# A change to a kernel

A Trainium2 kernel in Tile for eight cores. Each change is traced through the code before it is run; then its result is given, and at the end why.

## The inputs

From the reference program:

~~~python
kernel_name = 'mk_decoder_preln_d1_seqx_r2_7c1945'
~~~

The reference program's inputs, by name, type and shape, before any split over the cores:

~~~text
x: bfloat16 [4, 1024, 512]
ctx_768: bfloat16 [4, 1024, 384]
L0_attn_Wa: bfloat16 [512, 16]
L0_attn_ba: bfloat16 [16]
L0_attn_We: bfloat16 [512, 16]
L0_attn_be: bfloat16 [16]
L0_attn_Wi: bfloat16 [512, 512]
L0_attn_Wo: bfloat16 [512, 512]
L0_attn_Wv: bfloat16 [512, 512]
L0_attn_Wout: bfloat16 [512, 512]
L0_attn_chi: bfloat16 [16]
L0_attn_beta_p: bfloat16 [16]
L0_attn_iv_p: bfloat16 [16]
L0_attn_ov_p: bfloat16 [16]
L0_xattn_Wq: bfloat16 [512, 512]
L0_xattn_bq: bfloat16 [512]
L0_xattn_Wk: bfloat16 [384, 512]
L0_xattn_bk: bfloat16 [512]
L0_xattn_Wv: bfloat16 [384, 512]
L0_xattn_bv: bfloat16 [512]
L0_xattn_Wo: bfloat16 [512, 512]
L0_xattn_bo: bfloat16 [512]
L0_ffn_Win: bfloat16 [512, 64]
L0_ffn_bin_: bfloat16 [64]
L0_ffn_W1: bfloat16 [64, 16]
L0_ffn_b1: bfloat16 [64, 16]
L0_ffn_W2: bfloat16 [64, 16]
L0_ffn_b2: bfloat16 [64]
L0_ffn_Wout: bfloat16 [64, 512]
L0_ffn_bout: bfloat16 [512]
~~~

## The kernel

This version passes the check below.

~~~python
import collections
import contextlib
import math
import ml_dtypes
import numpy as np
from concourse import bass, mybir
from concourse.masks import make_identity
from concourse.replica_groups import get_hbm_peer
BF = mybir.dt.bfloat16
F32 = mybir.dt.float32
AF = mybir.ActivationFunctionType
ALU = mybir.AluOpType
P = 128
NQ = 256
SCALE = 1.0 / math.sqrt(32.0)
EPS = 1e-5
def input_shard_spec():
    return {}
def _const_block():
    c = np.zeros((P, P + P + 512), np.float32)
    for p in range(P):
        h, s, d = p // 32, (p % 32) // 16, p % 16
        q = h * 32 + (1 - s) * 16 + d
        c[q, p] = 1.0 if s == 0 else -1.0
        c[p, P + (p % 64)] = 1.0
    for h in range(16):
        for d in range(512):
            c[h, 2 * P + d] = 1.0 if d // 32 == h else 0.0
    return c
def kernel(tc, ins, outs):
    nc = tc.nc
    out = outs[0]
    xf = ins["x"][:, :, :].rearrange("b t d -> (b t) d")
    cf = ins["ctx_768"][:, :, :].rearrange("b t d -> (b t) d")
    of = out[:, :, :].rearrange("b t d -> (b t) d")
    with contextlib.ExitStack() as es:
        cst = es.enter_context(tc.sbuf_pool(name="cst", bufs=1))
        wrk = es.enter_context(tc.sbuf_pool(name="wrk", bufs=2))
        pp = es.enter_context(tc.sbuf_pool(name="pp", bufs=14))
        att = es.enter_context(tc.sbuf_pool(name="att", bufs=2))
        ps = es.enter_context(tc.psum_pool(name="ps", bufs=3))
        pao = ps
        pg = es.enter_context(tc.psum_pool(name="pg", bufs=2))
        def gt(dtype=F32):
            if dtype == BF:
                return pg.tile([P, 1024], BF, name="g", tag="g")
            return pg.tile([P, 512], F32, name="g", tag="g")
        mhalf = cst.tile([P, 8], F32, name="mhalf")
        hpi = cst.tile([P, 2], F32, name="hpi")
        ident = cst.tile([P, P], BF, name="ident")
        prm = cst.tile([16, 4], BF, name="prm")
        sel = cst.tile([16, 512], BF, name="sel")
        con = cst.tile([P, 2 * P], BF, name="con")
        cblk = _const_block().astype(ml_dtypes.bfloat16)
        ctab = nc.inline_tensor(np.ascontiguousarray(cblk[:, 0:2 * P]), name="ctab")
        stab = nc.inline_tensor(np.ascontiguousarray(cblk[0:16, 2 * P:]), name="stab")
        perm = con[:, 0:P]
        i2 = con[:, P:2 * P]
        x = cst.tile([P, 4, 512], BF, name="x")
        xnT = cst.tile([P, 4, 512], BF, name="xnT")
        w1big = cst.tile([P, 4, 4, 512], BF, name="w1big", tag="tC")
        wk1, wq1, wv1 = w1big[:, 0], w1big[:, 1], w1big[:, 2]
        wae = cst.tile([P, 4, 32], BF, name="wae")
        aeb = cst.tile([P, 32], BF, name="aeb")
        ctx = cst.tile([P, 4, 384], BF, name="ctx")
        colf = cst.tile([P, 3, 4], F32, name="colf")
        colb = cst.tile([P, 3, 4], BF, name="colb")
        bo_row = cst.tile([P, 512], BF, name="bo_row")
        def wv(k):
            return ins[k][:, :].rearrange("(c p) n -> p c n", p=P)
        def wload(ap, n, name, c=4, tag=None):
            t = cst.tile([P, c, n], BF, name=name, tag=tag or name)
            nc.sync.dma_start(out=t[:], in_=ap)
            return t
        nc.gpsimd.memset(mhalf[:], -0.5)
        nc.gpsimd.memset(hpi[:, 0:1], math.pi / 2)
        nc.gpsimd.memset(hpi[:, 1:2], 0.0)
        pid = nc.sync.partition_id()
        own = pid * 512
        nc.scalar.dma_start(out=wk1[:, :, 0:256], in_=wv("L0_attn_Wo")[:, :, 0:256])
        for i, k in enumerate(("L0_attn_beta_p", "L0_attn_iv_p", "L0_attn_ov_p", "L0_attn_chi")):
            nc.gpsimd.dma_start(out=prm[:, i:i + 1], in_=ins[k][:].unsqueeze(1))
        nc.gpsimd.dma_start(out=sel[:], in_=stab[:, :])
        make_identity(nc, ident[:])
        xv = xf[bass.ds(own, 512), :].rearrange("(p t) d -> p t d", t=4)
        nc.sync.dma_start(out=x[:, 0, :], in_=xv[:, 0, :])
        nc.sync.dma_start(out=x[:, 1, :], in_=xv[:, 1, :])
        nc.sync.dma_start(out=wq1[:, :, 0:256], in_=wv("L0_attn_Wi")[:, :, 0:256])
        nc.sync.dma_start(out=x[:, 2:4, :], in_=xv[:, 2:4, :])
        nc.sync.dma_start(out=wae[:, :, 0:16], in_=wv("L0_attn_Wa"))
        nc.sync.dma_start(out=wae[:, :, 16:32], in_=wv("L0_attn_We"))
        nc.sync.dma_start(out=aeb[:, 0:16], in_=ins["L0_attn_ba"][:].partition_broadcast(P))
        nc.sync.dma_start(out=aeb[:, 16:32], in_=ins["L0_attn_be"][:].partition_broadcast(P))
        nc.sync.dma_start(out=wk1[:, :, 256:512], in_=wv("L0_attn_Wo")[:, :, 256:512])
        nc.sync.dma_start(out=wq1[:, :, 256:512], in_=wv("L0_attn_Wi")[:, :, 256:512])
        nc.sync.dma_start(out=wv1, in_=wv("L0_attn_Wv"))
        nc.sync.dma_start(out=con[:], in_=ctab[:, :])
        wo1 = wload(wv("L0_attn_Wout"), 512, "wo1", tag="tD")
        nc.sync.dma_start(out=ctx[:], in_=cf[bass.ds(own, 512), :].rearrange("(p t) d -> p t d", t=4))
        wk2 = wload(wv("L0_xattn_Wk"), 512, "wk2", c=3)
        wq2 = wload(wv("L0_xattn_Wq"), 512, "wq2")
        wo2 = wload(wv("L0_xattn_Wo"), 512, "wo2")
        wv2 = wload(wv("L0_xattn_Wv"), 512, "wv2", c=3)
        for i, k in enumerate(("L0_xattn_bq", "L0_xattn_bk", "L0_xattn_bv")):
            nc.sync.dma_start(out=colb[:, i, :], in_=ins[k][:].rearrange("(c p) -> p c", p=P))
        nc.sync.dma_start(out=bo_row[:], in_=ins["L0_xattn_bo"][:].partition_broadcast(P))
        KW = 2048
        VW = 4 * 16 * 34
        kv = {}
        for lay in (1, 2):
            for side in ("o", "p"):
                tags = {"1o": "tA", "1p": "tB"}
                kb = cst.tile([P, KW + VW], BF, name=f"kv{lay}{side}", tag=tags.get(f"{lay}{side}", f"kv{lay}{side}"))
                kv[lay, side] = (kb, kb[:, 0:KW].rearrange("p (c t) -> p c t", c=4),
                                 kb[:, KW:KW + VW].rearrange("p (t h k) -> p t h k", t=4, h=16))
        kt1, v1 = kv[1, "o"][1:]
        kt2, v2 = kv[2, "o"][1:]
        qt1 = cst.tile([P, 4, 512], BF, name="qt1")
        qt2 = cst.tile([P, 4, 512], BF, name="qt2")
        ctT = cst.tile([P, 3, 512], BF, name="ctT")
        gae = cst.tile([P, 4, 32], F32, name="gae")
        u8 = cst.tile([P, 4, 16], F32, name="u8")
        ex = cst.tile([P, 4, 16], F32, name="ex")
        x1b = cst.tile([P, 4, 512], F32, name="x1b", tag="x1b")
        x2 = x1b
        wo1r = cst.tile([P, 4, 512], BF, name="wo1r")
        bo_bc = cst.tile([P, 512], F32, name="bo_bc")
        zall = cst.tile([P, 128], F32, name="zall")
        th = cst.tile([P, 4, 4], F32, name="th")
        sc = cst.tile([P, 2, 4], F32, name="sc")
        sg = cst.tile([P, 2, 4], F32, name="sg")
        ff = cst.tile([P, 4], F32, name="ff")
        cc = cst.tile([P, 2, 4], F32, name="cc")
        xn1 = [wrk.tile([P, 2, 512], BF, name="xn", tag="xn") for _ in range(2)]
        w1f = cst.tile([P, 3, 8], F32, name="w1f")
        nb1 = cst.tile([P, 8], F32, name="nb1")
        binf = cst.tile([P, 1], F32, name="binf")
        dg = cst.tile([P, 8, P], BF, name="dg")
        gb = cst.tile([P, 1], F32, name="gb")
        wff = cst.tile([P, 4, P], BF, name="wff")
        wfo = cst.tile([P, 512], BF, name="wfo")
        binc = cst.tile([P, 1], BF, name="binc")
        w1c = cst.tile([P, 3, 8], BF, name="w1c")
        wb = cst.tile([64, 2, 16], BF, name="wb")
        b2c = cst.tile([64, 1], BF, name="b2c")
        wbp = cst.tile([64, 16], F32, name="wbp")
        class LN:
            def __init__(self, n):
                self.st = wrk.tile([P, n, 6], F32, name=f"st{n}", tag=f"st{n}")
                self.mv = wrk.tile([P, n, 2], F32, name=f"mv{n}", tag=f"mv{n}")
                self.rs = wrk.tile([P, n], F32, name=f"rs{n}", tag=f"rs{n}")
            def stats(self, i, s):
                nc.vector.bn_stats(self.st[:, i, :], s)
                nc.vector.bn_aggr(self.mv[:, i, :], self.st[:, i, :])
            def pow(self, a, b):
                nc.gpsimd.tensor_scalar(self.rs[:, a:b], self.mv[:, a:b, 1], EPS, None, op0=ALU.add)
                nc.gpsimd.tensor_tensor(self.rs[:, a:b], self.rs[:, a:b], mhalf[:, 0:b - a], op=ALU.pow)
            def apply(self, i, s, d):
                nc.vector.tensor_scalar(d, s, self.mv[:, i, 0:1], self.rs[:, i:i + 1],
                                        op0=ALU.subtract, op1=ALU.mult)
        def transpose(src, dst, ncol, copy):
            g = gt(BF)
            for c in range(ncol):
                nc.tensor.transpose(g[:, c * P:(c + 1) * P], src[:, c * P:(c + 1) * P], ident[:])
            copy(dst, g[:, 0:ncol * P].rearrange("p (c t) -> p c t", t=P))
        def proj(w, srcT, nch, g, off, n):
            pt = gt()
            for c in range(nch):
                nc.tensor.matmul(pt[:, 0:n], w[:, c, g * P:(g + 1) * P], srcT[:, c, off:off + n],
                                 start=(c == 0), stop=(c == nch - 1))
            return pt
        lnx = LN(4)
        def st1(t):
            lnx.stats(t, x[:, t, :])
        def ap1(t):
            lnx.apply(t, x[:, t, :], xn1[(t // 2) % 2][:, t % 2, :])
        def tr1(t, copy=nc.vector.tensor_copy):
            transpose(xn1[(t // 2) % 2][:, t % 2, :], xnT[:, :, t * P:(t + 1) * P], 4, copy)
        def emit_ae(j=0):
            pae = gt()
            pv = pae[:, 0:128].rearrange("p (t k) -> p t k", t=4)
            for i in range(4):
                t = 4 * j + i
                for c in range(4):
                    nc.tensor.matmul(pv[:, i, :], xnT[:, c, t * P:(t + 1) * P], wae[:, c, :],
                                     start=(c == 0), stop=(c == 3))
            sl = slice(4 * j, 4 * j + 4)
            nc.vector.tensor_tensor(gae[:, sl, :], pv, aeb[:].unsqueeze(1).to_broadcast([P, 4, 32]), op=ALU.add)
            nc.scalar.activation(gae[:, sl, :], gae[:, sl, :], AF.Exp, scale=-1.0)
        def emit_ae2(j=0):
            sl = slice(4 * j, 4 * j + 4)
            nc.vector.tensor_scalar(gae[:, sl, :], gae[:, sl, :], 1.0, None, op0=ALU.add)
            if j == 0:
                nc.vector.tensor_scalar(u8[:], gae[:, 0:4, 0:16], 1e-8, None, op0=ALU.mult)
            nc.vector.reciprocal(ex[:, sl, :], gae[:, sl, 16:32])
            nc.vector.tensor_copy(v1[:, sl, :, 32], ex[:, sl, :])
        def emit_k1(g, off, n):
            pt = proj(wk1, xnT, 4, g, off, n)
            nc.vector.tensor_copy(kt1[:, g, off:off + n], pt[:, 0:n])
        def emit_q1(g, off, n, copy=nc.vector.tensor_copy):
            pt = proj(wq1, xnT, 4, g, off, n)
            copy(qt1[:, g, off:off + n], pt[:, 0:n])
        def emit_v1(t):
            pt = gt()
            for c in range(4):
                nc.tensor.matmul(pt[:], xnT[:, c, t * P:(t + 1) * P], wv1[:, c, :], start=(c == 0), stop=(c == 3))
            nc.vector.tensor_tensor(v1[:, t, :, 0:32], pt[:].rearrange("p (h d) -> p h d", d=32),
                                    ex[:, t, :].unsqueeze(2).to_broadcast([P, 16, 32]), op=ALU.mult)
        def emit_coef():
            nc.gpsimd.tensor_scalar(sg[:], th[:, :, 1:3].rearrange("p c k -> p k c"), 0.5, 0.5, op0=ALU.mult, op1=ALU.add)
            nc.gpsimd.tensor_tensor(ff[:], sg[:, 0, :], sg[:, 1, :], op=ALU.mult)
            nc.gpsimd.tensor_tensor(ff[:], ff[:], th[:, :, 3], op=ALU.mult)
            for i in range(2):
                nc.gpsimd.tensor_tensor(cc[:, i, :], sc[:, i, :], ff[:], op=ALU.mult)
            nc.gpsimd.tensor_copy(colf[:], colb[:])
            nc.gpsimd.memset(v2[:, :, :, 32:34], 1.0)
        def emit_rot(c):
            pt = gt()
            nc.tensor.matmul(pt[:], perm, wo1[:, c, :], start=True, stop=True)
            tmp = wrk.tile([P, 512], F32, name="wtmp", tag="wtmp", bufs=1)
            nc.gpsimd.tensor_scalar(tmp[:], wo1[:, c, :], cc[:, 1, c:c + 1], 0.0, op0=ALU.mult, op1=ALU.add)
            nc.vector.scalar_tensor_tensor(wo1r[:, c, :], pt[:], cc[:, 0, c:c + 1], tmp[:], op0=ALU.mult, op1=ALU.add)
        def emit_bo():
            pt = gt()
            for c in range(4):
                nc.tensor.matmul(pt[:], colb[:, 2, c:c + 1].to_broadcast([P, P]), wo2[:, c, :],
                                 start=(c == 0), stop=(c == 3))
            nc.vector.tensor_tensor(bo_bc[:], pt[:], bo_row[:], op=ALU.add)
        def emit_ctT(t):
            transpose(ctx[:, t, :], ctT[:, :, t * P:(t + 1) * P], 3, nc.vector.tensor_copy)
        def emit_k2(g, j):
            pt = proj(wk2, ctT, 3, g, 0, 512)
            nc.vector.tensor_scalar(kt2[:, g, :], pt[:], colf[:, 1, g:g + 1], None, op0=ALU.add)
        def emit_v2(t):
            pt = gt()
            for c in range(3):
                nc.tensor.matmul(pt[:], ctT[:, c, t * P:(t + 1) * P], wv2[:, c, :], start=(c == 0), stop=(c == 2))
            nc.vector.tensor_copy(v2[:, t, :, 0:32], pt[:].rearrange("p (h d) -> p h d", d=32))
        def ffn_loads():
            for j in range(2):
                nc.sync.dma_start(out=wff[:, :, 64 * j:64 * j + 64], in_=wv("L0_ffn_Win"))
                sl = slice(64 * j, 64 * j + 64)
                nc.sync.dma_start(out=binc[sl, :], in_=ins["L0_ffn_bin_"][:].unsqueeze(1))
                for i, k in enumerate(("L0_ffn_W1", "L0_ffn_b1", "L0_ffn_W2")):
                    nc.sync.dma_start(out=w1c[sl, i, :], in_=ins[k][:, 8 * j:8 * j + 8])
            nc.sync.dma_start(out=wb[:, 0, :], in_=ins["L0_ffn_b1"][:, :])
            nc.sync.dma_start(out=wb[:, 1, :], in_=ins["L0_ffn_W2"][:, :])
            nc.sync.dma_start(out=b2c[:], in_=ins["L0_ffn_b2"][:].unsqueeze(1))
            nc.gpsimd.memset(wfo[:], 0.0)
            nc.sync.dma_start(out=wfo[0:64, :], in_=ins["L0_ffn_Wout"][:, :])
            nc.sync.dma_start(out=wfo[64:65, :], in_=ins["L0_ffn_bout"][:].unsqueeze(0))
        def ffn_consts():
            nc.gpsimd.tensor_copy(w1f[:], w1c[:])
            nc.gpsimd.tensor_scalar(nb1[:], w1c[:, 1, :], -1.0, 0.0, op0=ALU.mult, op1=ALU.add)
            nc.gpsimd.tensor_copy(binf[:], binc[:])
            nc.gpsimd.memset(dg[:], 0.0)
            for s in range(8):
                nc.gpsimd.tensor_scalar(dg[:, s, 0:64], i2[:, 0:64], w1f[:, 2, s:s + 1], 0.0, op0=ALU.mult, op1=ALU.add)
            nc.gpsimd.memset(gb[:], 0.0)
            nc.gpsimd.memset(gb[64:65, :], 1.0)
        def ffn_consts2():
            nc.vector.tensor_tensor(wbp[:], wb[:, 0, :], wb[:, 1, :], op=ALU.mult)
            nc.vector.tensor_reduce(gb[0:64, :], wbp[:], axis=mybir.AxisListType.X, op=ALU.add)
            nc.vector.tensor_tensor(gb[0:64, :], gb[0:64, :], b2c[:], op=ALU.add)
        class Blk:
            def __init__(self, lay, t0, nt, zs):
                self.lay, self.t0, self.nt, self.nq, self.zs = lay, t0, nt, nt * P, zs
                self.kpu = 4 // nt
        def emit_qk(b, g, kk, tl):
            qt = qt1 if b.lay == 1 else qt2
            us = [ps.tile([P, 2, b.kpu, b.nq], F32, name="s", tag="s") for _ in range(2)]
            for k2 in range(b.kpu):
                for h in range(4):
                    r = slice(32 * h, 32 * h + 32)
                    k = b.kpu * kk + k2
                    kt = kv[b.lay, "op"[k // 4]][1]
                    k0 = (k % 4) * P
                    nc.tensor.matmul(us[h // 2][:, h % 2, k2, :], kt[r, g, k0:k0 + P],
                                     qt[r, g, b.t0 * P:b.t0 * P + b.nq], start=True, stop=True,
                                     tile_position=(32 * h, 0))
            for j in range(2):
                nc.scalar.activation(tl[:, 2 * j:2 * j + 2], us[j][:], AF.Exp, scale=SCALE)
        def emit_pv(b, o, g, kk, tl):
            w = 34 if b.lay == 1 else 33
            last = 8 // b.kpu - 1
            ov = o[:, 0:b.nt * 136].rearrange("p (q h k) -> p q h k", q=b.nt, h=4)
            for h in range(4):
                for q in range(b.nt):
                    for k2 in range(b.kpu):
                        k = b.kpu * kk + k2
                        v = kv[b.lay, "op"[k // 4]][2]
                        nc.tensor.matmul(ov[:, q, h, 0:w], tl[:, h, k2, q * P:(q + 1) * P],
                                         v[:, k % 4, 4 * g + h, 0:w],
                                         start=(kk == 0 and h == 0 and q == 0 and k2 == 0),
                                         stop=(kk == last and h == 3 and q == b.nt - 1 and k2 == b.kpu - 1),
                                         skip_group_check=True)
        def emit_norm(b, o, g):
            nt = b.nt
            ov = o[:, 0:nt * 136].rearrange("p (q h k) -> p q h k", q=nt, h=4)
            r = wrk.tile([P, nt, 4], F32, name="r", tag=f"r{nt}")
            z = zall[:, b.zs + 4 * nt * g:b.zs + 4 * nt * (g + 1)].rearrange("p (q h) -> p q h", h=4)
            if b.lay == 1:
                nc.vector.tensor_copy(z, ov[:, :, :, 33])
                nc.vector.tensor_tensor(r[:], z, u8[:, b.t0:b.t0 + nt, 4 * g:4 * g + 4], op=ALU.mult)
                nc.vector.tensor_tensor(r[:], r[:], ov[:, :, :, 32], op=ALU.add)
                nc.vector.reciprocal(r[:], r[:])
            else:
                nc.vector.tensor_copy(z, ov[:, :, :, 32])
                nc.vector.reciprocal(r[:], z)
            av = b.attn[:].rearrange("p q (g h d) -> p q g h d", g=4, d=32)
            nc.vector.tensor_tensor(av[:, :, g], ov[:, :, :, 0:32],
                                    r[:].unsqueeze(3).to_broadcast([P, nt, 4, 32]), op=ALU.mult)
        def out_items(b, w, dst):
            def tr(q):
                def f():
                    if q == 0:
                        b.aT = wrk.tile([P, 4, b.nt, P], BF, name="aT", tag=f"aT{b.nt}")
                    transpose(b.attn[:, q, :], b.aT[:, :, q, :], 4, nc.vector.tensor_copy)
                return f
            def pr(q):
                def f():
                    pt = gt()
                    for c in range(4):
                        nc.tensor.matmul(pt[:], b.aT[:, c, q, :], w[:, c, :], start=(c == 0), stop=(c == 3))
                    dst(q, pt)
                return f
            return ([(300, 0 if q < b.nt - 1 else 700, tr(q), None) for q in range(b.nt)]
                    + [(1050, 0 if q < b.nt - 1 else 2200, pr(q), None) for q in range(b.nt)])
        def norm_items(b, src):
            def ap():
                for q in range(b.nt):
                    b.ln.apply(q, src(q), b.xn[:, q, :])
            def tr(q):
                def f():
                    transpose(b.xn[:, q, :], b.xT[:, :, q, :], 4, nc.vector.tensor_copy)
                return f
            return [(0, 700, ap, None)] + [(300, 0 if q < b.nt - 1 else 700, tr(q), None) for q in range(b.nt)]
        def ln_begin(b):
            b.ln = LN(b.nt)
            b.xn = wrk.tile([P, 2, 512], BF, name="xn", tag="xn")
            b.xT = wrk.tile([P, 4, b.nt, P], BF, name="xT", tag=f"xT{b.nt}")
        def mid_items(b):
            def dst(q, pt):
                if q == 0:
                    b.x1 = wrk.tile([P, 2, 512], F32, name="x1", tag="x1", bufs=1)
                    ln_begin(b)
                nc.vector.tensor_tensor(b.x1[:, q, :], pt[:], x[:, b.t0 + q, :], op=ALU.add)
                b.ln.stats(q, b.x1[:, q, :])
                if q == b.nt - 1:
                    b.ln.pow(0, b.nt)
                    for i in range(b.nt):
                        nc.gpsimd.tensor_tensor(x1b[:, b.t0 + i, :], b.x1[:, i, :], bo_bc[:], op=ALU.add)
            def q2(g):
                def f():
                    xTf = b.xT[:].rearrange("p c q t -> p c (q t)")
                    pt = gt()
                    for c in range(4):
                        nc.tensor.matmul(pt[:, 0:b.nq], wq2[:, c, g * P:(g + 1) * P], xTf[:, c, :], start=(c == 0), stop=(c == 3))
                    nc.vector.tensor_scalar(qt2[:, g, b.t0 * P:b.t0 * P + b.nq], pt[:, 0:b.nq], colf[:, 0, g:g + 1], None, op0=ALU.add)
                return f
            return (out_items(b, wo1r, dst) + norm_items(b, lambda i: b.x1[:, i, :])
                    + [(550, 0, q2(g), f"q2_{b.t0}_{g}") for g in range(4)])
        xo = cst.tile([P, 4, 512], BF, name="xo", tag="tD")
        def fin_items(b):
            nt, nq = b.nt, b.nq
            def dst(q, pt):
                if q == 0:
                    ln_begin(b)
                nc.vector.tensor_tensor(x2[:, b.t0 + q, :], pt[:], x1b[:, b.t0 + q, :], op=ALU.add)
                b.ln.stats(q, x2[:, b.t0 + q, :])
                if q == nt - 1:
                    b.ln.pow(0, nt)
            def ff1():
                xTf = b.xT[:].rearrange("p c q t -> p c (q t)")
                pt = gt()
                for c in range(4):
                    nc.tensor.matmul(pt[:, 0:nq], wff[:, c, :], xTf[:, c, :], start=(c == 0), stop=(c == 3))
                b.sT = wrk.tile([P, nq], BF, name="sT", tag=f"sT{nt}")
                nc.vector.tensor_scalar(b.sT[:], pt[:, 0:nq], binf[:], None, op0=ALU.add)
                b.hh = wrk.tile([P, 8, nq], BF, name="hh", tag="hh", bufs=1)
                for s in range(8):
                    nc.vector.tensor_scalar(b.hh[:, s, :], b.sT[:], w1f[:, 0, s:s + 1], nb1[:, s:s + 1], op0=ALU.mult, op1=ALU.max)
            def ff2():
                pg_ = gt()
                for s in range(8):
                    nc.tensor.matmul(pg_[:, 0:nq], dg[:, s, :], b.hh[:, s, :], start=(s == 0), stop=(s == 7))
                b.gT = wrk.tile([P, nq], BF, name="gT", tag=f"gT{nt}")
                nc.vector.tensor_scalar(b.gT[:], pg_[:, 0:nq], gb[:], None, op0=ALU.add)
            def ff3(q):
                def f():
                    po = gt()
                    nc.tensor.matmul(po[:], b.gT[:, q * P:(q + 1) * P], wfo[:], start=True, stop=True)
                    nc.vector.tensor_tensor(xo[:, b.t0 + q, :], po[:], x2[:, b.t0 + q, :], op=ALU.add)
                return f
            return (out_items(b, wo2, dst) + norm_items(b, lambda i: x2[:, b.t0 + i, :])
                    + [(nq * 2 + 40, 800 + nq * 3, ff1, None), (nq * 4 + 80, 600, ff2, None)]
                    + [(262, 0, ff3(q), None) for q in range(nt)] + [(0, 0, lambda: send(b), None)])
        ofv = of.rearrange("(r p t) d -> p r t d", r=8, t=4)
        def send(b):
            sl = slice(b.t0, b.t0 + b.nt)
            evt = cst.tile([P, 8, b.nt, 512], BF, name=f"every{b.t0}", tag={0: "tC", 2: "tA", 3: "tB"}[b.t0])
            ev = evt[:]
            with tc.collective(replica_groups=[list(range(8))], shared_outs=[ev], sems=1) as c:
                (recv,) = c.sems
                c.remote_dma_broadcast_einops(ev, xo[:, sl, :], remote_sem=recv, repeat="R p t d -> S p R t d")
                c.wait_inc(recv, 16, acquire=[ev])
            nc.sync.dma_start(out=ofv[:, :, sl, :], in_=ev)
        QK, PV, UNIT, MAXP = 480, 432, 904, 13
        clk = {"pe": 0.0, "act": 0.0}
        ends = []
        class Chain:
            def __init__(self, items):
                self.q = collections.deque(items)
                self.ready = clk["pe"]
            def pop(self):
                c, gap, f, n = self.q.popleft()
                clk["pe"] = max(clk["pe"], self.ready) + c
                self.ready = clk["pe"] + gap
                f()
                if n:
                    done.add(n)
        done = set()
        chains = []
        pend = collections.deque()
        blocks = []
        cur = {"n": (0, 0)}
        def need(n):
            if n in done:
                return
            for ch in chains:
                if any(i[3] == n for i in ch.q):
                    while n not in done:
                        ch.pop()
                    return
            raise AssertionError(n)
        def vname(b, k):
            return f"v{b.lay}_{k}" if k < 4 else f"v{b.lay}s"
        def pv_pop():
            b, g, kk, tl, t = pend.popleft()
            assert (g, kk) == cur["n"]
            n = 8 // b.kpu
            cur["n"] = (g, kk + 1) if kk + 1 < n else ((g + 1) % 4, 0)
            for k in range(b.kpu * kk, b.kpu * kk + b.kpu):
                need(vname(b, k))
            clk["pe"] = max(clk["pe"], t) + PV
            if kk == 0:
                cur["o"] = gt()
            emit_pv(b, cur["o"], g, kk, tl)
            if kk == 8 // b.kpu - 1:
                emit_norm(b, cur["o"], g)
                if g == 3:
                    ch = Chain(mid_items(b) if b.lay == 1 else fin_items(b))
                    ch.ready = clk["pe"] + 1500
                    chains.insert(1, ch)
        def pv_ok():
            if not pend or pend[0][4] > clk["pe"]:
                return False
            b, g, kk = pend[0][0:3]
            if (g, kk) != cur["n"]:
                return False
            return all(vname(b, k) in done for k in range(b.kpu * kk, b.kpu * kk + b.kpu))
        def fill(limit, early):
            npv = 0
            while True:
                if pv_ok() and npv < 2 and not early and clk["pe"] + 0.5 * PV <= limit:
                    pv_pop()
                    npv += 1
                    early = True
                    continue
                for ch in chains:
                    if ch.q and ch.ready <= clk["pe"] and clk["pe"] + 0.5 * ch.q[0][0] <= limit:
                        ch.pop()
                        break
                else:
                    if pv_ok() and npv < 2 and clk["pe"] + 0.5 * PV <= limit:
                        pv_pop()
                        npv += 1
                        continue
                    rs = [ch.ready for ch in chains if ch.q and ch.ready > clk["pe"]]
                    if pend and pend[0][4] > clk["pe"]:
                        rs.append(pend[0][4])
                    if rs and min(rs) + 100 < limit:
                        clk["pe"] = min(rs)
                        continue
                    return
                early = False if npv == 0 and nstep[0] > 16 else early
        nstep = [0]
        def step(b, g, kk):
            nonlocal pend
            if b.lay == 1:
                need(f"q1_{g}_{b.t0}")
                need(f"k1_{g}_{kk}" if kk < 2 else "k1s")
            else:
                need(f"q2_{min(b.t0, 2)}_{g}")
                for k in range(b.kpu * kk, b.kpu * kk + b.kpu):
                    need(f"k2_{g}_0" if k < 4 else "k2s")
            while len(pend) >= MAXP:
                pv_pop()
            i = len(ends)
            pe = clk["pe"]
            if i >= 2:
                pe = max(pe, ends[i - 2])
            pe += QK
            tl = pp.tile([P, 4, b.kpu, b.nq], BF, name="pt", tag="pt")
            emit_qk(b, g, kk, tl)
            for _ in range(2):
                clk["act"] = max(clk["act"], pe) + UNIT
                ends.append(clk["act"])
            clk["pe"] = pe
            pend.append((b, g, kk, tl, clk["act"] + 100))
            if b is blocks[0]:
                pend = collections.deque(sorted(pend, key=lambda e: e[1:3]))
            nstep[0] += 1
            fill(clk["act"] - QK, nstep[0] <= 12)
        cstack = contextlib.ExitStack()
        ccx = cstack.enter_context(tc.collective(replica_groups=[list(range(8))],
                                             shared_outs=[kv[1, "p"][0][:], kv[2, "p"][0][:]], sems=5))
        passed = []
        with tc.manual_schedule(engines={mybir.EngineType.PE, mybir.EngineType.Activation, mybir.EngineType.DVE,
                                         mybir.EngineType.Pool}):
            nc.vector.memset(v1[:, :, :, 33:34], 1.0)
            st1(0)
            lnx.pow(0, 1)
            st1(1)
            lnx.pow(1, 2)
            ap1(0)
            tr1(0, nc.scalar.copy)
            ap1(1)
            tr1(1)
            emit_k1(0, 0, 256)
            emit_q1(0, 0, 256, nc.scalar.copy)
            prp = gt()
            for c in range(4):
                nc.tensor.matmul(prp[:, 4 * c:4 * c + 4], sel[:, c * P:(c + 1) * P], prm[:, :], start=True, stop=True)
            prv = prp[:, 0:16].rearrange("p (c k) -> p c k", k=4)
            nc.scalar.activation(th[:, :, 0:3], prv[:, :, 0:3], AF.Tanh, scale=0.5)
            nc.scalar.activation(th[:, :, 3:4], prv[:, :, 3:4], AF.Tanh)
            nc.scalar.activation(sc[:, 0, :], th[:, :, 0], AF.Sin, scale=math.pi / 2, bias=hpi[:, 0:1])
            nc.scalar.activation(sc[:, 1, :], th[:, :, 0], AF.Sin, scale=-math.pi / 2, bias=hpi[:, 1:2])
            st1(2)
            st1(3)
            lnx.pow(2, 4)
            ffn_loads()
            done.update({"q1_0_0", "k1_0_0"})
            def lt(ts, pw):
                def f():
                    for t in ts:
                        st1(t)
                    lnx.pow(*pw)
                return f
            def aps(*ts):
                def f():
                    for t in ts:
                        ap1(t)
                return f
            def K(g, off, n, name):
                return (n * 2.05, 0, lambda: emit_k1(g, off, n), name)
            def Q(g, t0):
                return (550, 0, lambda: emit_q1(g, t0 * P, 256), f"q1_{g}_{t0}")
            def V(t):
                return (1050, 0, lambda: emit_v1(t), f"v1_{t}")
            def nop():
                pass
            def xs(lay, part):
                def f():
                    sl = slice(0, KW) if part == 0 else slice(KW, KW + VW)
                    sem = ccx.sems[2 * (lay - 1) + part]
                    dst, src = kv[lay, "p"][0][:, sl], kv[lay, "o"][0][:, sl]
                    if not passed:
                        passed.append(ccx.remote_sem_update_broadcast(ccx.sems[4]).ins.remote_sem_inc())
                    for arm in tc.SwitchCoreId([mybir.EngineType.Pool], n=128):
                        info = get_hbm_peer(arm.pa)
                        ccx.remote_dma(dst, src, remote_sem=sem, pid=info.peer_pid, routing_id=info.peer_routing_id,
                                       dma_engine_mask=info.peer_dma_mask)
                    ccx.wait_inc(sem, 16, acquire=[dst])
                    if (lay, part) == (2, 1):
                        ccx.wait_inc(ccx.sems[4], passed[0], acquire=[dst])
                        cstack.close()
                return (0, 0, f, f"{'kv'[part]}{lay}s")
            S = [K(1, 0, 256, "k1_1_0"), Q(1, 0), (0, 0, aps(2, 3), None),
                 (300, 0, lambda: tr1(2), None), (300, 0, lambda: tr1(3), None),
                 K(0, 256, 256, "k1_0_1"), K(1, 256, 256, "k1_1_1"), (300, 0, lambda: emit_ae(), None),
                 K(2, 0, 512, "k1_2_0"), (0, 0, nop, "k1_2_1"), Q(2, 0), (0, 0, lambda: emit_ae2(), None),
                 K(3, 0, 512, "k1_3_0"), (0, 0, nop, "k1_3_1"), Q(3, 0), xs(1, 0),
                 V(0), V(1), V(2), V(3), xs(1, 1), Q(0, 2), Q(1, 2), Q(2, 2), Q(3, 2)]
            chains.append(Chain(S))
            R = [(0, 0, emit_coef, None)] + [(262, 0, (lambda c=c: emit_rot(c)), None) for c in range(4)]
            R += [(1050, 0, emit_bo, None)]
            R += [(220, 0, (lambda t=t: emit_ctT(t)), None) for t in range(4)]
            R += [(0, 0, ffn_consts, None)]
            def K2(g, j):
                return (800, 0, lambda: emit_k2(g, j), f"k2_{g}_{j}")
            R += [K2(g, 0) for g in range(4)] + [xs(2, 0)]
            R += [(800, 0, (lambda t=t: emit_v2(t)), f"v2_{t}") for t in range(4)] + [xs(2, 1)]
            R += [(0, 0, ffn_consts2, None)]
            chains.append(Chain(R))
            A1, B1 = Blk(1, 0, 2, 0), Blk(1, 2, 2, 32)
            A2, B2, C2 = Blk(2, 0, 2, 64), Blk(2, 2, 1, 96), Blk(2, 3, 1, 112)
            first = [(0, 0), (1, 0), (0, 1), (1, 1), (2, 0), (2, 1), (3, 0), (3, 1)] + [(g, kk) for g in range(4) for kk in (2, 3)]
            blocks.extend((A1, B1, A2, B2, C2))
            for b in blocks:
                b.attn = att.tile([P, b.nt, 512], BF, name="attn", tag=f"attn{b.nt}")
                order = [(g, kk) for g in range(4) for kk in range(8 // b.kpu)]
                if b is A1:
                    order = first
                for (g, kk) in order:
                    step(b, g, kk)
            while pend:
                pv_pop()
            while any(ch.q for ch in chains):
                for ch in chains:
                    if ch.q:
                        ch.pop()
                        break
~~~

## The check

Each version is built for the chip and then run in the instruction-level simulator with its race detector on. The run must end, and the outputs must be finite and agree with the reference within bounds. A version can fail by a data race, a semaphore race, a deadlock, NaN or inf, wrong values, a read of memory that it has not written, or a refusal by the build. The simulator fills memory that was never written with NaN and refuses most reads of bytes that still belong to an earlier tile. Tile gives a tile its slot at its first write; tiles of one tag take their slots in the order in which the code first writes them, while other ready work may be reordered; a deadlock over slots is found when the kernel is built.

## Change 1, to the kernel above

~~~diff
--- before.py
+++ after.py
@@ -36,7 +36,7 @@
     with contextlib.ExitStack() as es:
         cst = es.enter_context(tc.sbuf_pool(name="cst", bufs=1))
         wrk = es.enter_context(tc.sbuf_pool(name="wrk", bufs=2))
-        pp = es.enter_context(tc.sbuf_pool(name="pp", bufs=14))
+        pp = es.enter_context(tc.sbuf_pool(name="pp", bufs=13))
         att = es.enter_context(tc.sbuf_pool(name="att", bufs=2))
         ps = es.enter_context(tc.psum_pool(name="ps", bufs=3))
         pao = ps
@@ -262,6 +262,9 @@
             nc.vector.tensor_tensor(wbp[:], wb[:, 0, :], wb[:, 1, :], op=ALU.mult)
             nc.vector.tensor_reduce(gb[0:64, :], wbp[:], axis=mybir.AxisListType.X, op=ALU.add)
             nc.vector.tensor_tensor(gb[0:64, :], gb[0:64, :], b2c[:], op=ALU.add)
+        class It:
+            def __init__(self, pe, fn, name=None, dve=0, post=0, gap=None):
+                self.pe, self.fn, self.name, self.dve, self.post, self.gap = pe, fn, name, dve, post, gap
         class Blk:
             def __init__(self, lay, t0, nt, zs):
                 self.lay, self.t0, self.nt, self.nq, self.zs = lay, t0, nt, nt * P, zs
@@ -324,8 +327,8 @@
                         nc.tensor.matmul(pt[:], b.aT[:, c, q, :], w[:, c, :], start=(c == 0), stop=(c == 3))
                     dst(q, pt)
                 return f
-            return ([(300, 0 if q < b.nt - 1 else 700, tr(q), None) for q in range(b.nt)]
-                    + [(1050, 0 if q < b.nt - 1 else 2200, pr(q), None) for q in range(b.nt)])
+            return ([It(300, tr(q), dve=330, gap=None if q < b.nt - 1 else 0) for q in range(b.nt)]
+                    + [It(1050, pr(q), dve=600, post=730, gap=None if q < b.nt - 1 else 700 + 200 * b.nt) for q in range(b.nt)])
         def norm_items(b, src):
             def ap():
                 for q in range(b.nt):
@@ -334,7 +337,7 @@
                 def f():
                     transpose(b.xn[:, q, :], b.xT[:, :, q, :], 4, nc.vector.tensor_copy)
                 return f
-            return [(0, 700, ap, None)] + [(300, 0 if q < b.nt - 1 else 700, tr(q), None) for q in range(b.nt)]
+            return [It(0, ap, dve=400 * b.nt, gap=0)] + [It(300, tr(q), dve=330, gap=None if q < b.nt - 1 else 0) for q in range(b.nt)]
         def ln_begin(b):
             b.ln = LN(b.nt)
             b.xn = wrk.tile([P, 2, 512], BF, name="xn", tag="xn")
@@ -359,7 +362,7 @@
                     nc.vector.tensor_scalar(qt2[:, g, b.t0 * P:b.t0 * P + b.nq], pt[:, 0:b.nq], colf[:, 0, g:g + 1], None, op0=ALU.add)
                 return f
             return (out_items(b, wo1r, dst) + norm_items(b, lambda i: b.x1[:, i, :])
-                    + [(550, 0, q2(g), f"q2_{b.t0}_{g}") for g in range(4)])
+                    + [It(550, q2(g), f"q2_{b.t0}_{g}", dve=400) for g in range(4)])
         xo = cst.tile([P, 4, 512], BF, name="xo", tag="tD")
         def fin_items(b):
             nt, nq = b.nt, b.nq
@@ -377,7 +380,7 @@
                     nc.tensor.matmul(pt[:, 0:nq], wff[:, c, :], xTf[:, c, :], start=(c == 0), stop=(c == 3))
                 b.sT = wrk.tile([P, nq], BF, name="sT", tag=f"sT{nt}")
                 nc.vector.tensor_scalar(b.sT[:], pt[:, 0:nq], binf[:], None, op0=ALU.add)
-                b.hh = wrk.tile([P, 8, nq], BF, name="hh", tag="hh", bufs=1)
+                b.hh = wrk.tile([P, 8, nq], BF, name="hh", tag=f"hh{nt}", bufs=3 - nt)
                 for s in range(8):
                     nc.vector.tensor_scalar(b.hh[:, s, :], b.sT[:], w1f[:, 0, s:s + 1], nb1[:, s:s + 1], op0=ALU.mult, op1=ALU.max)
             def ff2():
@@ -393,8 +396,8 @@
                     nc.vector.tensor_tensor(xo[:, b.t0 + q, :], po[:], x2[:, b.t0 + q, :], op=ALU.add)
                 return f
             return (out_items(b, wo2, dst) + norm_items(b, lambda i: x2[:, b.t0 + i, :])
-                    + [(nq * 2 + 40, 800 + nq * 3, ff1, None), (nq * 4 + 80, 600, ff2, None)]
-                    + [(262, 0, ff3(q), None) for q in range(nt)] + [(0, 0, lambda: send(b), None)])
+                    + [It(nq * 2 + 40, ff1, dve=260, post=2000, gap=0), It(nq * 4 + 80, ff2, dve=260, gap=0)]
+                    + [It(262, ff3(q), dve=600) for q in range(nt)] + [It(0, lambda: send(b))])
         ofv = of.rearrange("(r p t) d -> p r t d", r=8, t=4)
         def send(b):
             sl = slice(b.t0, b.t0 + b.nt)
@@ -405,20 +408,34 @@
                 c.remote_dma_broadcast_einops(ev, xo[:, sl, :], remote_sem=recv, repeat="R p t d -> S p R t d")
                 c.wait_inc(recv, 16, acquire=[ev])
             nc.sync.dma_start(out=ofv[:, :, sl, :], in_=ev)
-        QK, PV, UNIT, MAXP = 480, 432, 904, 13
-        clk = {"pe": 0.0, "act": 0.0}
+        QK, PV, UNIT, MAXP = 480, 432, 904, 12
+        clk = {"pe": 0.0, "act": 0.0, "dve": 0.0}
         ends = []
+        banks = [0.0, 0.0]
         class Chain:
             def __init__(self, items):
                 self.q = collections.deque(items)
                 self.ready = clk["pe"]
+            def bank(self):
+                return min((t, i) for i, t in enumerate(banks) if i != cur.get("bank"))
+            def start(self):
+                t = max(clk["pe"], self.ready)
+                return max(t, self.bank()[0]) if self.q[0].pe else t
             def pop(self):
-                c, gap, f, n = self.q.popleft()
-                clk["pe"] = max(clk["pe"], self.ready) + c
-                self.ready = clk["pe"] + gap
-                f()
-                if n:
-                    done.add(n)
+                t = self.start()
+                it = self.q.popleft()
+                if it.pe:
+                    clk["pe"] = t + it.pe
+                    clk["dve"] = max(clk["dve"], clk["pe"] + 170) + it.dve
+                    banks[self.bank()[1]] = clk["dve"] + 110
+                    clk["dve"] += it.post
+                else:
+                    clk["dve"] = max(clk["dve"], t) + it.dve
+                if it.gap is not None:
+                    self.ready = clk["dve"] + 110 + it.gap
+                it.fn()
+                if it.name:
+                    done.add(it.name)
         done = set()
         chains = []
         pend = collections.deque()
@@ -428,7 +445,7 @@
             if n in done:
                 return
             for ch in chains:
-                if any(i[3] == n for i in ch.q):
+                if any(i.name == n for i in ch.q):
                     while n not in done:
                         ch.pop()
                     return
@@ -442,16 +459,25 @@
             cur["n"] = (g, kk + 1) if kk + 1 < n else ((g + 1) % 4, 0)
             for k in range(b.kpu * kk, b.kpu * kk + b.kpu):
                 need(vname(b, k))
-            clk["pe"] = max(clk["pe"], t) + PV
+            clk["pe"] = max(clk["pe"], t)
             if kk == 0:
                 cur["o"] = gt()
+                tb, cur["bank"] = min((t, i) for i, t in enumerate(banks))
+                clk["pe"] = max(clk["pe"], tb)
+            clk["pe"] += PV
             emit_pv(b, cur["o"], g, kk, tl)
             if kk == 8 // b.kpu - 1:
                 emit_norm(b, cur["o"], g)
+                clk["dve"] = max(clk["dve"], clk["pe"] + 170) + 800
+                banks[cur["bank"]] = clk["dve"] + 110
+                cur["bank"] = None
                 if g == 3:
                     ch = Chain(mid_items(b) if b.lay == 1 else fin_items(b))
-                    ch.ready = clk["pe"] + 1500
-                    chains.insert(1, ch)
+                    ch.ready = clk["dve"] + 110
+                    if b.lay == 1:
+                        chains.insert(1, ch)
+                    else:
+                        chains.append(ch)
         def pv_ok():
             if not pend or pend[0][4] > clk["pe"]:
                 return False
@@ -459,31 +485,30 @@
             if (g, kk) != cur["n"]:
                 return False
             return all(vname(b, k) in done for k in range(b.kpu * kk, b.kpu * kk + b.kpu))
+        def pv_start():
+            if not pend or tuple(pend[0][1:3]) != cur["n"]:
+                return None
+            b, g, kk, tl, t = pend[0]
+            if not all(vname(b, k) in done for k in range(b.kpu * kk, b.kpu * kk + b.kpu)):
+                return None
+            return max(clk["pe"], t, min(banks) if kk == 0 else 0)
         def fill(limit, early):
             npv = 0
             while True:
-                if pv_ok() and npv < 2 and not early and clk["pe"] + 0.5 * PV <= limit:
-                    pv_pop()
+                cand = []
+                t = pv_start()
+                if t is not None and npv < 2:
+                    cand.append((max(t, clk["pe"]), 9 if early or npv else 0, PV, pv_pop))
+                for i, ch in enumerate(chains):
+                    if ch.q:
+                        cand.append((ch.start(), i + 1, ch.q[0].pe, ch.pop))
+                cand = [c for c in cand if c[0] + 0.5 * c[2] <= limit]
+                if not cand:
+                    return
+                t, pr, c, f = min(cand, key=lambda c: (c[0] + 150 * c[1], c[1]))
+                if f is pv_pop or f == pv_pop:
                     npv += 1
-                    early = True
-                    continue
-                for ch in chains:
-                    if ch.q and ch.ready <= clk["pe"] and clk["pe"] + 0.5 * ch.q[0][0] <= limit:
-                        ch.pop()
-                        break
-                else:
-                    if pv_ok() and npv < 2 and clk["pe"] + 0.5 * PV <= limit:
-                        pv_pop()
-                        npv += 1
-                        continue
-                    rs = [ch.ready for ch in chains if ch.q and ch.ready > clk["pe"]]
-                    if pend and pend[0][4] > clk["pe"]:
-                        rs.append(pend[0][4])
-                    if rs and min(rs) + 100 < limit:
-                        clk["pe"] = min(rs)
-                        continue
-                    return
-                early = False if npv == 0 and nstep[0] > 16 else early
+                f()
         nstep = [0]
         def step(b, g, kk):
             nonlocal pend
@@ -511,7 +536,7 @@
             if b is blocks[0]:
                 pend = collections.deque(sorted(pend, key=lambda e: e[1:3]))
             nstep[0] += 1
-            fill(clk["act"] - QK, nstep[0] <= 12)
+            fill(clk["act"] - QK - 80, nstep[0] <= 10)
         cstack = contextlib.ExitStack()
         ccx = cstack.enter_context(tc.collective(replica_groups=[list(range(8))],
                                              shared_outs=[kv[1, "p"][0][:], kv[2, "p"][0][:]], sems=5))
@@ -554,11 +579,11 @@
                         ap1(t)
                 return f
             def K(g, off, n, name):
-                return (n * 2.05, 0, lambda: emit_k1(g, off, n), name)
+                return It(n * 2.05, lambda: emit_k1(g, off, n), name, dve=330 if n == 256 else 600)
             def Q(g, t0):
-                return (550, 0, lambda: emit_q1(g, t0 * P, 256), f"q1_{g}_{t0}")
+                return It(550, lambda: emit_q1(g, t0 * P, 256), f"q1_{g}_{t0}", dve=330)
             def V(t):
-                return (1050, 0, lambda: emit_v1(t), f"v1_{t}")
+                return It(1050, lambda: emit_v1(t), f"v1_{t}", dve=600)
             def nop():
                 pass
             def xs(lay, part):
@@ -576,23 +601,21 @@
                     if (lay, part) == (2, 1):
                         ccx.wait_inc(ccx.sems[4], passed[0], acquire=[dst])
                         cstack.close()
-                return (0, 0, f, f"{'kv'[part]}{lay}s")
-            S = [K(1, 0, 256, "k1_1_0"), Q(1, 0), (0, 0, aps(2, 3), None),
-                 (300, 0, lambda: tr1(2), None), (300, 0, lambda: tr1(3), None),
-                 K(0, 256, 256, "k1_0_1"), K(1, 256, 256, "k1_1_1"), (300, 0, lambda: emit_ae(), None),
-                 K(2, 0, 512, "k1_2_0"), (0, 0, nop, "k1_2_1"), Q(2, 0), (0, 0, lambda: emit_ae2(), None),
-                 K(3, 0, 512, "k1_3_0"), (0, 0, nop, "k1_3_1"), Q(3, 0), xs(1, 0),
+                return It(0, f, f"{'kv'[part]}{lay}s")
+            S = [K(1, 0, 256, "k1_1_0"), Q(1, 0), It(0, aps(2, 3), dve=700, gap=0),
+                 It(300, lambda: tr1(2), dve=330), It(300, lambda: tr1(3), dve=330, gap=0),
+                 K(0, 256, 256, "k1_0_1"), K(1, 256, 256, "k1_1_1"), It(300, emit_ae, dve=200, gap=700),
+                 K(2, 0, 512, "k1_2_0"), It(0, nop, "k1_2_1"), Q(2, 0), It(0, emit_ae2, dve=900, gap=0),
+                 K(3, 0, 512, "k1_3_0"), It(0, nop, "k1_3_1"), Q(3, 0), xs(1, 0),
                  V(0), V(1), V(2), V(3), xs(1, 1), Q(0, 2), Q(1, 2), Q(2, 2), Q(3, 2)]
             chains.append(Chain(S))
-            R = [(0, 0, emit_coef, None)] + [(262, 0, (lambda c=c: emit_rot(c)), None) for c in range(4)]
-            R += [(1050, 0, emit_bo, None)]
-            R += [(220, 0, (lambda t=t: emit_ctT(t)), None) for t in range(4)]
-            R += [(0, 0, ffn_consts, None)]
-            def K2(g, j):
-                return (800, 0, lambda: emit_k2(g, j), f"k2_{g}_{j}")
-            R += [K2(g, 0) for g in range(4)] + [xs(2, 0)]
-            R += [(800, 0, (lambda t=t: emit_v2(t)), f"v2_{t}") for t in range(4)] + [xs(2, 1)]
-            R += [(0, 0, ffn_consts2, None)]
+            R = [It(0, emit_coef)] + [It(262, (lambda c=c: emit_rot(c)), dve=600) for c in range(4)]
+            R += [It(1050, emit_bo, dve=600)]
+            R += [It(220, (lambda t=t: emit_ctT(t)), dve=290) for t in range(4)]
+            R += [It(0, ffn_consts)]
+            R += [It(800, (lambda g=g: emit_k2(g, 0)), f"k2_{g}_0", dve=600) for g in range(4)] + [xs(2, 0)]
+            R += [It(800, (lambda t=t: emit_v2(t)), f"v2_{t}", dve=600) for t in range(4)] + [xs(2, 1)]
+            R += [It(0, ffn_consts2, dve=300)]
             chains.append(Chain(R))
             A1, B1 = Blk(1, 0, 2, 0), Blk(1, 2, 2, 32)
             A2, B2, C2 = Blk(2, 0, 2, 64), Blk(2, 2, 1, 96), Blk(2, 3, 1, 112)
@@ -608,7 +631,4 @@
             while pend:
                 pv_pop()
             while any(ch.q for ch in chains):
-                for ch in chains:
-                    if ch.q:
-                        ch.pop()
-                        break
+                min((ch for ch in chains if ch.q), key=lambda ch: ch.start()).pop()
~~~

### Trace

1. The hunks in order.
- `pp` bufs 14 to 13: slots of tag `pt`.
- New class `It`: a host-side record replacing the tuples.
- `out_items`, `norm_items`, `mid_items`: the same closures, with new cost numbers.
- `hh`: tag `hh`, bufs 1, becomes `hh{nt}`, bufs `3 - nt`.
- `fin_items`: the same closures as `It`.
- `MAXP` 13 to 12, `clk["dve"]`, `banks`, `Chain.start/pop`, `need`, `pv_pop`, `pv_start`, `fill`: these alter the order in which PE, DVE, ACT and Pool instructions are written.
- Fin chains are appended, no longer inserted at 1. The final drain takes the chain with the smallest `start()`.
- `S` and `R` lists: the same items in the same order.

2. Space. A `pt` tile is `[P, 4, b.kpu, b.nq]` BF with kpu*nq = 512, so 4096 B; one slot fewer frees 4096 B. `hh` was one slot of 8*256*2 = 4096 B. Now `hh2` has one slot of 4096 B and `hh1` has two of 8*128*2 = 2048 B, 8192 B in all. The net growth is 0, so no new shortage.

3. Python legality. `cur = {"n": (0, 0)}` has no `"bank"` at first, and `cur.get("bank")` returns None, so `bank()` sees both entries. In `pv_pop` the `t` of `min((t, i) for i, t in enumerate(banks))` is local to the generator. `min(cand, key=...)` compares only numbers. `It(300, emit_ae, ...)` calls `emit_ae()` with j = 0. `need` uses `i.name`. `start()` is called only where `ch.q` is true. Every pass of `fill` removes an item or a pending unit, so it ends.

4. Can `pt` slots deadlock? `while len(pend) >= MAXP: pv_pop()` leaves at most 11 pending before a new tile, so 12 tiles are unread or new, and there are 13 slots. The PV of any older tile is already written on PE ahead of the new QK, so the exp waits only on earlier PE work. A1 is issued out of order, for example (1,0) before (0,1), and consumed sorted. With slots taken from a free pool, any released tile serves.

5. Does `assert (g, kk) == cur["n"]` hold under forced pops? The first 8 A1 steps give kk 0 and 1 for all g; then come (0,2), (0,3), (1,2). A forced pop needs 12 pending, hence at least 12 steps. By then (0,2) to (1,3) are present, and (0,0), (0,1), (0,2), (0,3), (1,0) follow in sorted order. If four have gone already, 12 pending needs 16 steps, when all A1 units exist. The assertion holds. Unforced pops test `tuple(pend[0][1:3]) != cur["n"]`.

6. Can an A1 mid item read `wo1r` or `bo_bc` before `R` writes them? The mid chain is inserted ahead of `R`, so the first trips matter.
- Step 1: pe = 480, act = 1808, limit = 1248. K(1) starts at 480: pe 1005, dve 1505, bank0 1615. Q(1) would need 1005 + 275 = 1280 > 1248, so it stays. `emit_coef` goes at 1005, and rot 0 at 1005 + 131: pe 1267, dve 2105, bank1 2215.
- Step 2: `need("q1_1_0")` pops Q at 1615: pe 2165, dve 2665, bank0 2775. QK brings pe to 2645 and act to 4453; limit 3893. `aps` goes, setting S ready at 3475. Rot 1 goes at 2645 (key 2945 against 3625 for S), then rot 2 at 2907, within the limit.
- Rot 3 and `emit_bo` are next in `R`. S stalls again after `tr1(3)` (gap 0), after `emit_ae` (gap 700) and after `emit_ae2`.
The last A1 PV is appended at step 16 with t = act + 100, beyond that step's limit, so the mid chain begins at step 17 or later. Rot and bo are about 1.3 us of remaining PE cost against those stalls, so they precede it.

7. Is it safe that `R` begins so early? `emit_coef` reads `th` and `sc`, written by ACT before the chains, and `colb`, loaded by a sync DMA already written. `emit_rot` reads `perm` and `wo1`, also loaded earlier. `ffn_consts` follows `ffn_loads()`. PE or Pool may stall on a DMA, but those DMAs do not depend on chain work. Closed.

8. Could `R` reach `xs(2, 1)`, which calls `cstack.close()`, before `xs(1, 1)`? `R` would need four ctT, four k2 and four v2 more, about 7.3 us of PE cost. The stalls of S before its `xs(1, 1)` are a few short DVE gaps, and S has the lower key when both wait on a bank. `need("v1s")` during A1 PVs also forces `xs(1, 1)`. The inversion is not reached.

9. PSUM tag `g`, two slots. An open `o` holds one across its kk range; chain items take the other and finish inside the item. `need` is called before `gt()` in `pv_pop`, and `emit_norm` is written before the next `o`. So no third live tile exists. Tile's dependency tracking, not the cost model, supplies the waits.

10. Rotating tiles. `x1` has one slot for A1 and B1: B1's mid chain starts after its last PV, which comes after A2's first step; that step's `need("q2_0_0")` has already written A1's readers of `x1`. `st2`, `xT2`, `aT2`, `attn2` have two slots for A1, B1, A2. The A2 fin chain starts after B2's first step, hence after A2's own steps, which need `q2_0_0` to `q2_0_3`, so A1 has finished with its `st2`, `xT2` and `aT2` slots; A2's `attn2` tile is first written by `emit_norm` after A2's first step, whose `need("q2_0_0")` has already written A1's reads of its own. What remains of B1's `xT` reads sits in the other slot.

11. `xn` has two slots: xn1 twice, then A1, B1, A2, B2, C2. C2's first write needs A2's or B2's transposes written earlier. The A2 fin chain has about 5.5 us of PE cost plus gaps, and B2 and C2 bring 16 steps of 1808, about 29 us, so A2 is past its transposes when C2's chain is created.

12. B2 and C2 may interleave in the drain. `st1`, `aT1`, `xT1`, `sT1`, `gT1`, `hh1` each have two slots; with a single `hh` this could have crossed, and `bufs=3 - nt` provides the second. `xo` slices differ. `send` uses `tC`, `tA`, `tB`, whose earlier tiles `w1big` and `kv1` have had their last reads written before layer 2's fin. Every core traces the same order, so the collectives match.

13. `gb` for `ff2`: `ffn_consts2` is the last item of `R`, behind `xs(2, 1)`, which the A2 PVs force. With pe = 0 it needs no bank and `R` lies ahead of the fin chain; A2's remaining PVs leave many fills for it.

14. The change re-orders work but keeps each chain's internal order. The riskiest new access is A1's read of `wo1r` against the cost-driven `R`; the `R` pops in steps 1 and 2 close most of it. The remaining doubts are the slot order of `pt` in A1 and some unsimulated middle trips. The forecast is a pass.

Verdict before the run: it passes the check (chance of passing: 82 in 100).

### Result

The version passed the check.

## Why change 1 passed

A near version deadlocked:

~~~text
concourse.bass_interp.DeadlockException: Deadlock detected!
Tile hh_3471 (needed by I-3472, InstTensorScalarPtr from kernel.py::385) is waiting for a slot of tag 'hh' (without tag= or offset=, a tile's tag is its name) of pool 'wrk' (bufs=1); all of that tag's slots are held by hh_3359.
If the tiles on a line above must be live at the same time, raise bufs= for their tag or give some of them another tag.
Core 0, ins I-3473, InstTensorScalarPtr from kernel.py::385 deadlocked waiting for instruction I-3472, InstTensorScalarPtr from kernel.py::385 to start in instruction I-3473
[cut]
~~~

From that version to this one:

~~~diff
--- before.py
+++ after.py
@@ -37,5 +37,5 @@
         cst = es.enter_context(tc.sbuf_pool(name="cst", bufs=1))
         wrk = es.enter_context(tc.sbuf_pool(name="wrk", bufs=2))
-        pp = es.enter_context(tc.sbuf_pool(name="pp", bufs=14))
+        pp = es.enter_context(tc.sbuf_pool(name="pp", bufs=13))
         att = es.enter_context(tc.sbuf_pool(name="att", bufs=2))
         ps = es.enter_context(tc.psum_pool(name="ps", bufs=3))
@@ -381,5 +381,5 @@
                 b.sT = wrk.tile([P, nq], BF, name="sT", tag=f"sT{nt}")
                 nc.vector.tensor_scalar(b.sT[:], pt[:, 0:nq], binf[:], None, op0=ALU.add)
-                b.hh = wrk.tile([P, 8, nq], BF, name="hh", tag="hh", bufs=1)
+                b.hh = wrk.tile([P, 8, nq], BF, name="hh", tag=f"hh{nt}", bufs=3 - nt)
                 for s in range(8):
                     nc.vector.tensor_scalar(b.hh[:, s, :], b.sT[:], w1f[:, 0, s:s + 1], nb1[:, s:s + 1], op0=ALU.mult, op1=ALU.max)
@@ -409,5 +409,5 @@
                 c.wait_inc(recv, 16, acquire=[ev])
             nc.sync.dma_start(out=ofv[:, :, sl, :], in_=ev)
-        QK, PV, UNIT, MAXP = 480, 432, 904, 13
+        QK, PV, UNIT, MAXP = 480, 432, 904, 12
         clk = {"pe": 0.0, "act": 0.0, "dve": 0.0}
         ends = []
@@ -475,5 +475,8 @@
                     ch = Chain(mid_items(b) if b.lay == 1 else fin_items(b))
                     ch.ready = clk["dve"] + 110
-                    chains.insert(1, ch)
+                    if b.lay == 1:
+                        chains.insert(1, ch)
+                    else:
+                        chains.append(ch)
         def pv_ok():
             if not pend or pend[0][4] > clk["pe"]:
@@ -629,6 +632,3 @@
                 pv_pop()
             while any(ch.q for ch in chains):
-                for ch in chains:
-                    if ch.q:
-                        ch.pop()
-                        break
+                min((ch for ch in chains if ch.q), key=lambda ch: ch.start()).pop()
~~~

The easiest place to break was `b.hh`. `ff1` writes it on DVE and `ff2` reads it on PE, as separate chain items, and another block's items may be written between them. PE and DVE are under `tc.manual_schedule`, so they follow the written order.

The near version had `tag="hh", bufs=1` for all three layer-2 blocks. It also inserted each newer fin chain at index 1, ahead of the older one, and its final loop emptied the first non-empty chain. The message says hh_3471 waits for the only slot, held by hh_3359. The likely order, with the blocks not named, is: older `ff1`, newer `ff1`, newer `ff2`, older `ff2`. The newer `ff2` matmuls then wait on PE for the newer `hh`, which waits for the older `ff2` queued behind them.

Here `tag=f"hh{nt}", bufs=3 - nt` gives A2 the single `hh2` slot and B2 and C2 one `hh1` slot each. Three tiles, three slots: no `hh` slot is ever reused, so no order of items can close that cycle. `chains.append(ch)` also puts the older fin chain first in the list, but the `min` on `start()` can still interleave B2 and C2 in the drain, so the slot count is what settles it. The rule comes from the message: tiles live together need slots of their own.

On a chip. No chip run of this version is shown, and a pass in the simulator leaves that open.

The trace in hindsight. The forecast was right; step 12 decided it and named the crossing that a single `hh` allows.

Step 6 is false in its numbers. "act = 1808, limit = 1248": two units from 480 give act 2288, limit 1728. "so it stays": Q(1) starts at about 1005, needs 1280 and is popped in step 1, as are `aps` and `emit_coef`. "rot 0 at 1005 + 131": rot 0 would start at 1615 and need 1746, so it waits for step 2. "act to 4453; limit 3893": these are 4096 and 3536. "then rot 2": step 2 takes rot 0 and rot 1; rot 2 would need 3596. "Rot 3 and `emit_bo` are next" is therefore false too: rot 2, rot 3 and `emit_bo` remain after step 2, about 1.6 us of PE cost and not 1.3. "`need("q1_1_0")` pops Q at 1615" is false as well, since Q(1) is already done by then.

Its conclusion, rot and bo ahead of the mid chain, was estimated; the pass settles it.

To carry over. When a scheduler change lets chains of different blocks interleave, count for each tag the tiles that can be live between a writer item and its separate reader item, against that tag's `bufs`. Then check whether a newer block's reader can be written ahead of the older one's on an in-order engine.
